# A change to a kernel

A Trainium2 kernel in raw Bass. Each change is traced through the code before it is run; then its result is given, and at the end why.

## The inputs

From the reference program:

~~~python
kernel_name = 'mk_adj_ffn_d2_adj_256_6cd0a5'
~~~

The reference program's inputs, by name, type and shape:

~~~text
x: float32 [4096, 256]
adj: float32 [4096, 4096]
L0_gnn_W: float32 [256, 256]
L0_gnn_B: float32 [256]
L0_ffn_W_in: float32 [256, 1160]
L0_ffn_conv_w: float32 [640, 4]
L0_ffn_conv_b: float32 [640]
L0_ffn_dt_bias: float32 [8]
L0_ffn_A_log: float32 [8]
L0_ffn_D: float32 [8]
L0_ffn_norm_w: float32 [512]
L0_ffn_W_out: float32 [512, 256]
L0_ffn_W_lin: float32 [256, 256]
L0_ffn_b_lin: float32 [256]
L1_gnn_gcn_w: float32 [256, 256]
L1_gnn_gcn_b: float32 [256]
L1_gnn_ln_g: float32 [256]
L1_gnn_ln_b: float32 [256]
L1_gnn_w_in: float32 [256, 1024]
L1_gnn_conv_w: float32 [512, 4]
L1_gnn_conv_b: float32 [512]
L1_gnn_w_xp: float32 [512, 48]
L1_gnn_w_dt: float32 [16, 512]
L1_gnn_b_dt: float32 [512]
L1_gnn_A_log: float32 [512, 16]
L1_gnn_D_skip: float32 [512]
L1_gnn_w_out: float32 [512, 256]
L1_ffn_Wr: float32 [256, 8]
L1_ffn_br: float32 [8]
L1_ffn_W1: float32 [8, 256, 512]
L1_ffn_b1: float32 [8, 512]
L1_ffn_W2: float32 [8, 512, 256]
L1_ffn_b2: float32 [8, 256]
L1_ffn_gamma: float32 [256]
L1_ffn_beta: float32 [256]
~~~

## The kernel

This version passes the check below. Parts that the changes do not touch are left out, as marked.

~~~python
import numpy as np
import concourse.bass as bass
from concourse import mybir
from contextlib import ExitStack
F32 = mybir.dt.float32
U32 = mybir.dt.uint32
ALU = mybir.AluOpType
ACT = mybir.ActivationFunctionType
AX = mybir.AxisListType
N, D, TB = 4096, 256, 512
NB = N // TB
NJ = N // 128
# ... lines 13 to 19 left out
for _name, _n in (("cw0", 24), ("cb0", 6), ("cw1", 16), ("cb1", 4), ("D0", 4), ("nw", 4), ("blin", 2), ("gcnb", 2),
                  ("lng", 2), ("lnb", 2), ("bdt", 4), ("A1", 64), ("D1", 4), ("gamma", 2), ("beta", 2)):
    COLS[_name] = (_at, _n)
    _at += _n
NCOL = _at
HALVED = COLS["D0"][0]
NROW = 256 + 32 + 8
class Line:
# ... lines 28 to 39 stand in the diff
        for after, fn, sem, step in self.ops:
            for s, value in flat(after):
                if seen.get(id(s), 0) < value:
                    seen[id(s)] = value
                    engine.wait_ge(s, value)
# ... lines 45 to 50 stand in the diff
def flat(after):
    for a in after:
        if a is None:
            continue
        if isinstance(a, list):
            yield from flat(a)
        else:
            yield a
class Slot:
    def __init__(self, buf):
        self.buf, self.free = buf, []
class Ring:
    def __init__(self, bufs):
        self.slots, self.at = [Slot(b) for b in bufs], 0
    def take(self):
        s = self.slots[self.at % len(self.slots)]
        self.at += 1
        assert s.free is not None, "the slot has no reader yet"
        over, s.free = s.free, None
        return s, over
def build(nc, t):
    with ExitStack() as ctx:
        def sem(name):
            return ctx.enter_context(nc.semaphore(name))
        def sb(c, name, shape, dt=F32):
            return c.enter_context(nc.sbuf_tensor(name, shape, dt))
        PE, DVE, SCA, POOL, SP = (Line(sem(n)) for n in ("s_pe", "s_dve", "s_act", "s_pool", "s_sp"))
        lanes = {}
        def lane(name):
            if name not in lanes:
                lanes[name] = Lane(sem("d_" + name))
            return lanes[name]
        def mm(out, lhsT, rhs, start, stop, *after, signal=False, skip=False):
            return PE(lambda e: e.matmul(out, lhsT, rhs, start=start, stop=stop, skip_group_check=skip),
                      *after, signal=signal)
        def tr(out, in_, ident, *after, signal=False):
            return PE(lambda e: e.transpose(out, in_, ident), *after, signal=signal)
        table = [None]
        def act(out, in_, func, *after, scale=1.0, bias=0.0, accum=None):
            need = {ACT.Ln: LNEXP, ACT.Exp: LNEXP, ACT.Tanh: TANH, ACT.Gelu: GELU}.get(func)
            if need is not None and table[0] != need:
                table[0] = need
                SCA(lambda e: e.preload_act_table_set(need), signal=False)
            if accum is None:
                return SCA(lambda e: e.activation(out, in_, func, bias=bias, scale=scale), *after)
            return SCA(lambda e: e.activation(out, in_, func, bias=bias, scale=scale, accum_out=accum), *after)
        def tt(line, out, a, b, op, *after):
            return line(lambda e: e.tensor_tensor(out, a, b, op), *after)
        def ts(line, out, a, s1, s2, op0, op1, *after):
            if op1 is None:
                return line(lambda e: e.tensor_scalar(out, a, s1, None, op0), *after)
            return line(lambda e: e.tensor_scalar(out, a, s1, s2, op0, op1), *after)
        def stt(out, a, s, b, op0, op1, *after):
            return DVE(lambda e: e.scalar_tensor_tensor(out, a, s, b, op0, op1), *after)
        def barrier():
            now = [(l.sem, l.count) for l in (PE, DVE, SCA, POOL) if l.count]
            now += [(l.sem, l.count) for l in lanes.values() if not l.sem in raw_sems]
            return now
        P = [ctx.enter_context(nc.psum_tensor(f"ps{i}", [128, 512], F32)) for i in range(8)]
        consts = sb(ctx, "consts", [128, 5, 128])
# ... lines 111 to 117 stand in the diff
        c_tok = SP.dma(lane("consts"), consts[:, :, :], t["consts"])
        k_tok = SP.dma(lane("cols"), cols[:, :], t["cols"])
        k_tok = ts(DVE, cols[:, 0:HALVED], cols[:, 0:HALVED], 0.5, None, ALU.mult, None, k_tok)
        NCH = NB * NJ // 2
        raw_tok = {}
        raw_lanes = [lane(f"raw{i}") for i in range(4)]
        raw_sems = [l.sem for l in raw_lanes]
        def load_raw(g, *after):
            if g >= 2 * NCH:
                return
            ib, q = divmod(g % NCH, NJ // 2)
            raw_tok[g] = SP.dma(raw_lanes[g % 4], raw[g % 4][:, :, :], t["adjT"][ib, :, 2 * q:2 * q + 2, :], *after)
        for g in range(4):
            load_raw(g)
        def layer_norm(take, x, xc, sq, r, x_tok, free):
            m, over = take()
            for k in range(2):
                tok = mm(m.buf[:, :], avg, x[:, k, :], k == 0, k == 1, over, x_tok, c_tok, signal=k == 1)
            sub = tt(DVE, xc[:, :, :], x[:, :, :], m.buf[:, None, :].broadcast_to([128, 2, TB]), ALU.subtract, tok, free)
            m.free = [sub]
            yield
            s = act(sq[:, :, :], xc[:, :, :], ACT.Square, sub, free)
            v, over = take()
            for k in range(2):
                tok = mm(v.buf[:, :], avg, sq[:, k, :], k == 0, k == 1, over, s, signal=k == 1)
            yield
            l = act(r[:, :], v.buf[:, :], ACT.Ln, tok, free, bias=EPS)
            v.free = [l]
            l = act(r[:, :], r[:, :], ACT.Exp, l, scale=-0.5)
            yield
            done[0] = tt(DVE, xc[:, :, :], xc[:, :, :], r[:, None, :].broadcast_to([128, 2, TB]), ALU.mult, l)
        done = [None]
        def run(gen):
# ... lines 151 to 157 stand in the diff
        Wc = sb(cA, "Wc", [128, 4, D])
# ... lines 159 to 173 stand in the diff
        rdA = sb(cA, "rdA", [128, 8, 128])
        E = [sb(cA, f"E{i}", [128, 8, 128]) for i in range(2)]
        xdt = [sb(cA, f"xdt{i}", [128, 512]) for i in range(2)]
        xdec = sb(cA, "xdec", [128, 512])
        bn = sb(cA, "bn", [128, 64])
        cbm = sb(cA, "cbm", [128, 128])
        tmp = sb(cA, "tmp", [128, 512])
        Y2 = sb(cA, "Y2", [128, 4, 512])
        YT = sb(cA, "YT", [128, 4, TB])
        h0 = sb(cA, "hs0", [64, 512])
        hd = sb(cA, "hd", [64, 512])
        w0_tok = SP.dma(lane("W0"), W0[:, :, :], t["W0"])
        rows_tok = SP.dma(lane("rows"), rows[:, :], t["rows"].broadcast_to([128, NROW]))
# ... lines 187 to 189 left out
        ring = Ring(P[2:8])
        take = ring.take
# ... lines 192 to 197 left out
        for m in range(4):
            b, over = take()
            for k in range(2):
                tok = mm(b.buf[:, 0:256], woutT[:, k, m * 128:(m + 1) * 128], YT[:, k, 0:256], k == 0, k == 1,
                         over, wout_tok, wlin_tok, signal=k == 1)
# ... lines 203 to 218 left out
        P_free = [[], []]
        P_tok = [None, None]
        msg1_tok = {}
        def product_a(ib):
            if ib == 0:
                prep_a(0)
                prep_a(1)
            for q in range(NJ // 2):
                g = ib * (NJ // 2) + q
                prep_a(g + 2)
# ... lines 229 to 235 stand in the diff
                            P_tok[d] = tok
                    if l == 0:
                        yield
                w_free[g] = tok
                yield
        x_free = []
        def messages_0(ib, xb, xc, sq, rr, ln):
            x_tok = SP.dma(lane("x" + ln), xb[:, :, :], t["xT"][:, :, ib * TB:(ib + 1) * TB], bufs.get(ln))
            yield from layer_norm(take, xb, xc, sq, rr, x_tok, bufs.get(ln))
            xn = done[0]
            yield
            last = []
            for s in range(4):
                b, over = take()
# ... lines 250 to 256 stand in the diff
            bufs[ln] = last
        bufs = {}
        p = product_a(0)
        second = (cc[:, 0:2, :], cc[:, 2:4, :], cc[:, 4:6, :], th[:, 0, :])
        for pair in range(NB // 2):
            one_, two = messages_0(2 * pair, xb, xc, sq, rr, "a"), messages_0(2 * pair + 1, *second, "b")
            next(one_)
            live = [one_, two]
            while live:
                for gen in list(live):
                    if next(gen, "end") == "end":
                        live.remove(gen)
            for _ in range(8):
                next(p, None)
        run(p)
# ... lines 272 to 286 stand in the diff
            for s in range(4):
                for k in range(2):
# ... lines 289 to 295 stand in the diff
            a = act(av, av, ACT.Ln, a, bias=1.0)
            dt_tok = stt(dt, v, 0.0, av, ALU.max, ALU.add, a)
            dA_tok = tt(DVE, dA.rearrange("p (c h) -> p c h", c=4), dt.rearrange("p (c h) -> p c h", c=4),
                        Abc[:, None, :].broadcast_to([128, 4, 8]), ALU.mult, dt_tok, a_tok)
            yield
            cv = []
            for m in range(6):
                w = 128 if m < 4 else 64
                c0 = 512 + 128 * m if m < 4 else 1024 + 64 * (m - 4)
                b, over = take()
                for k in range(2):
                    tok = mm(b.buf[0:w, :], Win[:, k, c0:c0 + w], xc[:, k, :], k == 0, k == 1, over, signal=k == 1)
                a = act(xbc[0:w, m, 3:TB + 3], b.buf[0:w, :], ACT.Identity, tok, halo_tok)
# ... lines 309 to 315 stand in the diff
                yield
            halo_tok = [POOL(lambda e: e.tensor_copy(xbc[:, 0:4, 0:3], xbc[:, 0:4, TB:TB + 3]), cv),
                        POOL(lambda e: e.tensor_copy(xbc[0:64, 4:6, 0:3], xbc[0:64, 4:6, TB:TB + 3]), cv)]
            for s in range(4):
                b, over = take()
# ... lines 321 to 328 stand in the diff
            tf = free["th"]
            for what, w in ((cc[:, 0:2, :], 128), (cc[:, 2:4, :], 128), (cc[0:64, 4:6, :], 64),
                            (z[:, 0:2, :], 128), (z[:, 2:4, :], 128)):
                a = act(th[0:w, :, :], what, ACT.Tanh, cv, zt, tf)
# ... lines 333 to 348 stand in the diff
                Es, xd = E[s % 2], xdt[s % 2]
                rd = tt(POOL, rdA[:, :, :], tri[:, None, :].broadcast_to([128, 8, 128]),
                        dA[:, 8 * s:8 * s + 8, None].broadcast_to([128, 8, 128]), ALU.mult, dA_tok, rd_free)
                seg = []
                for i in range(2):
                    b, over = take()
                    rd_free = mm(b.buf[:, :], trig, rdA[:, 4 * i:4 * i + 4, :].rearrange("p h l -> p (h l)"), True, True,
                                 over, rd, signal=True)
                    a = act(Es[:, 4 * i:4 * i + 4, :].rearrange("p h l -> p (h l)"), b.buf[:, :], ACT.Exp, rd_free,
                            free.get(("E", s % 2)))
# ... lines 359 to 384 left out
                off = mm(Yo.buf[:, :], cc[0:64, 5, ts_], h0[:, :], True, True, over, h_tok, signal=True)
                Y, over = take()
                for m in range(4):
                    mm(Y.buf[:, m * 128:(m + 1) * 128], cc[:, m, ts_], diagD[:, m, :], m == 0, False, over, dd_tok,
                       skip=True)
                for h in range(8):
                    dia = mm(Y.buf[:, h * 64:(h + 1) * 64], Es[:, h, :], xd[:, h * 64:(h + 1) * 64], False, h == 7,
                             M_tok, xd_tok, signal=h == 7, skip=True)
                free[("E", s % 2)] = dia
                S, over = take()
                st = mm(S.buf[0:64, :], bn[:, :], xdec[:, :], True, True, over, bn_tok, xdec_tok, signal=True)
# ... lines 396 to 402 stand in the diff
                a = tt(DVE, tmp[:, :], tmp[:, :], Y.buf[:, :], ALU.add, a, dia)
# ... lines 404 to 416 stand in the diff
                y3 = ts(DVE, Y2[:, s, :], Y2[:, s, :], rms[:, s:s + 1], None, ALU.mult, None, rms_tok)
                b, over = take()
                for m in range(4):
                    tok = tr(b.buf[:, m * 128:(m + 1) * 128], Y2[:, s, m * 128:(m + 1) * 128], ident, over, y3,
                             signal=m == 3)
                yt = act(YT[:, :, s * 128:(s + 1) * 128], b.buf[:, :].rearrange("p (m l) -> p m l", m=4), ACT.Identity,
                         tok, free.get("YT"))
# ... lines 424 to 426 left out
            free["Y2"] = tok
            for m in range(2):
                b, over = take()
                for k in range(4):
                    tok = mm(b.buf[:, :], Wc[:, k, m * 128:(m + 1) * 128], YT[:, k, :], k == 0, k == 3, over, yt, wc_tok,
                             signal=k == 3)
                x2 = stt(xb[:, m, :], b.buf[:, :], col("blin", m), xb[:, m, :], ALU.add, ALU.add, tok)
                b.free = [x2]
# ... lines 435 to 452 stand in the diff
        raw_free = {}
        def product_b(ib):
            for q in range(NJ // 2):
                g = NCH + ib * (NJ // 2) + q
# ... lines 457 to 463 stand in the diff
                            P_tok[d] = tok
                    if l == 0:
# ... lines 466 to 487 stand in the diff
        w1 = sb(cB, "w1", [128, 2, 1024])
        wxp = sb(cB, "wxp", [128, 4, 48])
        wdt = sb(cB, "wdt", [16, 512])
        wo1 = sb(cB, "wo1", [128, 4, D])
        sums = sb(cB, "sums", [128, 2, NB])
        u = [sb(cB, f"u{i}", [128, 4, TB]) for i in range(2)]
# ... lines 494 to 504 stand in the diff
        x3 = sb(cB, "x3", [128, 2, TB])
# ... lines 506 to 517 stand in the diff
        wo1_tok = SP.dma(lane("wo1"), wo1[:, :, :], t["wo1"], over_a)
        w_tok1 = ts(DVE, w1[:, :, 512:1024], w1[:, :, 512:1024], 0.5, None, ALU.mult, None, w_tok1, over_a)
        A1 = cols[:, COLS["A1"][0]:COLS["A1"][0] + 64]
        a = act(A1, A1, ACT.Exp, k_tok)
        A1_tok = ts(DVE, A1, A1, -1.0, None, ALU.mult, None, a)
        halo1 = [POOL(lambda e: e.memset(xcb[:, :, 0:3], 0.0), over_a)]
        hst_tok = [POOL(lambda e: e.memset(hst[:, :, :], 0.0), over_a)]
# ... lines 525 to 538 stand in the diff
                xn = ts(DVE, hb[:, k, :], hb[:, k, :], col("lng", k), col("lnb", k), ALU.mult, ALU.add, a)
            yield
            cv = []
            for m in range(4):
                b, over = takeb()
                for k in range(2):
                    tok = mm(b.buf[:, :], w1[:, k, m * 128:(m + 1) * 128], hb[:, k, :], k == 0, k == 1, over, xn, w_tok1,
                             signal=k == 1)
                a = act(xcb[:, m, 3:TB + 3], b.buf[:, :], ACT.Identity, tok, halo1)
# ... lines 548 to 558 left out
            for m in range(4):
                b, over = takeb()
                for k in range(2):
                    tok = mm(b.buf[:, :], w1[:, k, 512 + m * 128:640 + m * 128], hb[:, k, :], k == 0, k == 1, over,
                             signal=k == 1)
                zt = act(sz[p][:, m, :], b.buf[:, :], ACT.Identity, tok, fb.get(("sz", p)))
# ... lines 565 to 568 left out
            for i in range(4):
                what = (u[p], sz[p])[i // 2][:, 2 * (i % 2):2 * (i % 2) + 2, :]
                a = act(th1[:, :, :], what, ACT.Tanh, cv, zt, tf)
                a = stt(what, th1[:, :, :], 1.0, what, ALU.add, ALU.mult, a)
                tf = [a]
                if i == 1:
                    u_tok[ib] = a
                if i == 3:
                    sz_tok[ib] = a
            yield
            b, over = takeb()
            for k in range(4):
                tok = mm(b.buf[0:48, :], wxp[:, k, :], u[p][:, k, :], k == 0, k == 3, over, u_tok[ib], wxp_tok,
# ... lines 582 to 589 stand in the diff
                         signal=True)
                v = ts(DVE, dtt[p][:, m, :], b.buf[:, :], col("bdt", m), None, ALU.add, None, tok, fb.get(("dt", p)))
                b.free = [v]
                if m % 2 == 0:
                    yield
                    continue
                what = dtt[p][:, m - 1:m + 1, :]
                a = act(th1[:, :, :], what, ACT.Abs, v, tf)
                a = act(th1[:, :, :], th1[:, :, :], ACT.Exp, a, scale=-1.0)
                a = act(th1[:, :, :], th1[:, :, :], ACT.Ln, a, bias=1.0)
                yield
                dt1_tok[ib] = stt(what, what, 0.0, th1[:, :, :], ALU.max, ALU.add, a)
                tf = [dt1_tok[ib]]
# ... lines 603 to 667 stand in the diff
        out_toks = []
        x3_free = [over_a]
        xs_tok, xn3_tok = {}, {}
        sum_toks = []
        def post_b(ib):
            nonlocal x3_free
            p = ib % 2
            blk = slice(ib * TB, (ib + 1) * TB)
            x_tok = SP.dma(lane("x3"), x3[:, :, :], t["x2"][:, :, blk], x2_tok[ib], x3_free)
            for m in range(2):
                b, over = takeb()
                for k in range(4):
                    tok = mm(b.buf[:, :], wo1[:, k, m * 128:(m + 1) * 128], u[p][:, k, :], k == 0, k == 3, over,
                             gate_tok[ib], wo1_tok, signal=k == 3)
                x_tok = tt(DVE, x3[:, m, :], x3[:, m, :], b.buf[:, :], ALU.add, tok, x_tok)
                b.free = [x_tok]
                yield
            fb[("u", p)] = [tok]
            xs_tok[ib] = SP.dma(lane(f"x3s{ib}"), t["x3"][:, :, blk], x3[:, :, :], x_tok)
            yield from layer_norm(takeb, x3, x3, sq1, r1, [x_tok], [xs_tok[ib]])
            xn = done[0]
            sum_toks.append(DVE(lambda e: e.tensor_reduce(sums[:, :, ib], x3[:, :, :], AX.X, ALU.add), xn))
            xn3_tok[ib] = SP.dma(lane(f"xn3{ib}"), t["xn3"][:, :, blk], x3[:, :, :], xn)
            x3_free = [xn3_tok[ib], sum_toks[-1]]
            yield
# ... lines 693 to 714 stand in the diff
        cC = ExitStack()
        mean = sb(cC, "mean", [128, 2])
        Wr = sb(cC, "Wr", [128, 2, 8])
        br = sb(cC, "br", [1, 8])
        q = sb(cC, "q", [1, 16, 8])
# ... lines 720 to 722 left out
        W2 = sb(cC, "W2", [128, 2, 4, D])
# ... lines 724 to 726 left out
        xn = [sb(cC, f"xn{i}", [128, 2, TB]) for i in range(3)]
# ... lines 728 to 744 left out
        for ib in range(3):
            load_c(ib)
        a = DVE(lambda e: e.tensor_reduce(mean[:, :], sums[:, :, :], AX.X, ALU.add), over_b, sum_toks)
        b, over = takec()
# ... lines 749 to 759 left out
        b.free = [a]
# ... lines 761 to 773 left out
        b, over = takec()
        tok = mm(b.buf[:, 0:2], one[0:1, :], row[11][:, 0:2], True, True, over, a, signal=True)
        tw_tok = DVE(lambda e: e.tensor_copy(tw[:, :], b.buf[:, 0:2]), tok)
        b.free = [tw_tok]
        e_tok = []
        for k in range(2):
# ... lines 780 to 786 left out
            SP.ops.append(([idx_tok], first, ln.sem, 16))
            e_tok.append((ln.sem, ln.count))
            for name, dst, pat in (("b1", b1[:, k, :], "o p m -> p (o m)"), ("W2", W2[:, k, :, :], "o p k f -> p (o k) f"),
# ... lines 790 to 792 left out
                SP.ops.append(([], lambda e, name=name, dst=dst, pat=pat, got=got: e.dma_start(
                    dst, t[name][bass.ds(got["v"], 1)].rearrange(pat)), ln.sem, 16))
                e_tok.append((ln.sem, ln.count))
# ... lines 796 to 833 left out
        for ib in range(NB):
# ... lines 835 to 845 left out
        def _(e):
# ... lines 847 to 849 left out
            for ln in lanes.values():
                e.wait_ge(ln.sem, ln.count)
# ... lines 852 to 863 left out
def kernel(**inputs):
# ... lines 865 to 880 left out
    parts = {
# ... lines 882 to 891 left out
    arrays = {
        "xT": tiles(a["x"].T),
# ... lines 894 to 898 left out
        "Wlin": tiles(a["L0_ffn_W_lin"]), "Wg": tiles(a["L1_gnn_gcn_w"]), "w1": tiles(a["L1_gnn_w_in"]),
# ... lines 900 to 902 left out
        "W2": a["L1_ffn_W2"].reshape(8, 4, 128, 256).transpose(0, 2, 1, 3),
        "b1": a["L1_ffn_b1"].reshape(8, 4, 128).transpose(0, 2, 1),
        "b2": a["L1_ffn_b2"].reshape(8, 2, 128).transpose(0, 2, 1),
    }
    arrays = {"in_" + k: np.ascontiguousarray(v) for k, v in arrays.items()}
# ... lines 908 to 914 stand in the diff
    r = run_bass_kernel_spmd(nc, [arrays], core_ids=[0])
    got = r.results[0]["out_0"]
    return np.ascontiguousarray(got.transpose(2, 1, 0).reshape(N, D))
~~~

## The check

Each version is built for the chip and then run in the instruction-level simulator with its race detector on. The run must end, and the outputs must be finite and agree with the reference within bounds. A version can fail by a data race, a semaphore race, a deadlock, NaN or inf, wrong values, a read of memory that it has not written, or a refusal by the build. The simulator fills memory that was never written with NaN and refuses most reads of bytes that still belong to an earlier tile. The race detector takes semaphore waits and drains, with what follows from them, as order. Queue order serves between TensorE's matmuls and transposes, except in the row-tile case below; on another engine it does not order a compute instruction's write after an earlier compute instruction's read, whatever the distance. It also counts as data races, when nothing orders them, two engines on one PSUM bank and 32-partition quadrant, reads included; two matmuls from different row tiles of one tiling mode into one bank and quadrant; and two Pool instructions in which different Q7 cores both read or both write the same 16 partitions, the cores being counted from each operand's start partition. A wait on an engine's compute instruction covers its earlier compute instructions. Most reads of SBUF or PSUM bytes last written under another tensor's name are refused, padding included.

## Change 1, to the kernel above

~~~diff
--- before.py
+++ after.py
@@ -28,12 +28,12 @@
     def __init__(self, sem):
         self.sem, self.count, self.ops = sem, 0, []
     def __call__(self, fn, *after, signal=True):
-        self.ops.append((list(after), fn, self.sem if signal else None, 1))
+        self.ops.append((list(flat(after)), fn, self.sem if signal else None, 1))
         self.count += signal
         return (self.sem, self.count) if signal else None
     def dma(self, lane, out, in_, *after, **kw):
         lane.count += 16
-        self.ops.append((list(after), lambda e: e.dma_start(out, in_, **kw), lane.sem, 16))
+        self.ops.append((list(flat(after)), lambda e: e.dma_start(out, in_, **kw), lane.sem, 16))
         return (lane.sem, lane.count)
     def play(self, engine):
         seen = {}
@@ -45,6 +45,18 @@
             ins = fn(engine)
             if sem is not None:
                 ins.then_inc(sem, step)
+def weave(*parts):
+    live = [[0, n, g] for g, n in parts]
+    while live:
+        part = min(live, key=lambda p: (p[0] + 1) / p[1])
+        part[0] += 1
+        if next(part[2], "end") == "end":
+            live.remove(part)
+def steps(gen, n):
+    for _ in range(n):
+        if next(gen, "end") == "end":
+            return
+        yield
 class Lane:
     def __init__(self, sem):
         self.sem, self.count = sem, 0
@@ -111,7 +123,7 @@
         ident, tri, trig, avg, one = (consts[:, i, :] for i in range(5))
         cols = sb(ctx, "cols", [128, NCOL])
         raw = [sb(ctx, f"raw{i}", [128, 2, TB]) for i in range(4)]
-        msg2 = sb(ctx, "msg2", [128, NJ, D])
+        msg = sb(ctx, "msg", [128, NJ, D])
         def col(name, i=0, n=1):
             a = COLS[name][0] + i
             return cols[:, a:a + n]
@@ -151,7 +163,6 @@
             for _ in gen:
                 pass
         cA = ExitStack()
-        msg1 = sb(cA, "msg1", [128, NJ, D])
         wgt = [sb(cA, f"wgt{i}", [128, 2, TB]) for i in range(3)]
         W0 = sb(cA, "W0", [128, 2, D])
         Win = sb(cA, "Win", [128, 2, 1160])
@@ -159,15 +170,18 @@
         rows = sb(cA, "rows", [128, NROW])
         Bbc, dtb, Abc = rows[:, 0:256], rows[:, 256:288], rows[:, 288:296]
         diagD = sb(cA, "diagD", [128, 4, 128])
-        xb = sb(cA, "xb", [128, 2, TB])
+        xbs = [sb(cA, f"xb{i}", [128, 2, TB]) for i in range(2)]
+        xb = xbs[0]
         xc = sb(cA, "xc", [128, 2, TB])
         sq = sb(cA, "sq", [128, 2, TB])
         rr = sb(cA, "rr", [128, TB])
         xbc = sb(cA, "xbc", [128, 6, TB + 3])
-        cc = sb(cA, "cc", [128, 6, TB])
+        ccs = [sb(cA, f"cc{i}", [128, 6, TB]) for i in range(2)]
+        cc = ccs[0]
         th = sb(cA, "th", [128, 2, TB])
-        z = sb(cA, "z", [128, 4, TB])
-        sm = sb(cA, "sm", [128, 8, 32])
+        zs = [sb(cA, f"z{i}", [128, 4, TB]) for i in range(2)]
+        sms = [sb(cA, f"sm{i}", [128, 4, 32]) for i in range(2)]
+        mst = sb(cA, "mst", [128, 4, D])
         ecd = sb(cA, "ecd", [128, 3, 4, 8])
         ms = sb(cA, "ms", [128, 4])
         rms = sb(cA, "rms", [128, 4])
@@ -229,7 +243,7 @@
                 for l in range(2):
                     j = 2 * q + l
                     for d in range(2):
-                        tok = mm(P[d][:, :], msg1[:, j, d * 128:(d + 1) * 128], wgt[g % 3][:, l, :], j == 0, j == NJ - 1,
+                        tok = mm(P[d][:, :], msg[:, j, d * 128:(d + 1) * 128], wgt[g % 3][:, l, :], j == 0, j == NJ - 1,
                                  w_tok[g], msg1_tok[j], P_free[d] if j == 0 else None,
                                  signal=(l == 1 and d == 1) or j == NJ - 1)
                         if j == NJ - 1:
@@ -250,7 +264,7 @@
                 for k in range(2):
                     tok = mm(b.buf[:, 0:256], xc[:, k, s * 128:(s + 1) * 128], W0[:, k, :], k == 0, k == 1,
                              over, xn, w0_tok, signal=k == 1)
-                msg1_tok[4 * ib + s] = tt(DVE, msg1[:, 4 * ib + s, :], b.buf[:, 0:256], Bbc, ALU.add, tok, rows_tok)
+                msg1_tok[4 * ib + s] = tt(DVE, msg[:, 4 * ib + s, :], b.buf[:, 0:256], Bbc, ALU.add, tok, rows_tok)
                 b.free = [msg1_tok[4 * ib + s]]
                 last = [tok]
                 yield
@@ -272,15 +286,20 @@
         h_tok, h_read = zero_tok, []
         x2_tok, msg2_tok = {}, {}
         halo_tok = zero_tok
-        free = {"xb": bufs["a"], "xc": bufs["a"], "cc": bufs["b"], "th": bufs["b"]}
-        def mamba_a(ib):
-            nonlocal h_tok, h_read, halo_tok
-            x_tok = SP.dma(lane("xa"), xb[:, :, :], t["xT"][:, :, ib * TB:(ib + 1) * TB], free["xb"])
+        free = {("xb", 0): bufs["a"], "xc": bufs["a"], ("cc", 0): bufs["b"], "th": bufs["b"]}
+        x1_tok, pre_tok = {}, {}
+        def evac_a(ib):
+            p = ib % 2
+            a = SP.dma(lane(f"xb{p}"), xbs[p][:, :, :], t["xT"][:, :, ib * TB:(ib + 1) * TB], free.get(("xb", p)))
             for k in range(2):
-                x_tok = tt(DVE, xb[:, k, :], xb[:, k, :], P[k][:, :], ALU.add, x_tok, P_tok[k])
-                P_free[k] = [x_tok]
-            yield
-            yield from layer_norm(take, xb, xc, sq, rr, x_tok, free["xc"])
+                a = tt(DVE, xbs[p][:, k, :], xbs[p][:, k, :], P[k][:, :], ALU.add, a, P_tok[k])
+                P_free[k] = [a]
+            x1_tok[ib] = a
+        def pre_a(ib):
+            nonlocal halo_tok
+            p = ib % 2
+            xb, cc, z, sm = xbs[p], ccs[p], zs[p], sms[p]
+            yield from layer_norm(take, xb, xc, sq, rr, x1_tok[ib], free["xc"])
             xn = done[0]
             yield
             b, over = take()
@@ -289,7 +308,7 @@
                     tok = mm(b.buf[:, 8 * s:8 * s + 8], xc[:, k, s * 128:(s + 1) * 128], Win[:, k, 1152:1160],
                              k == 0, k == 1, over, xn, win_tok, signal=k == 1)
             v, av, dt, dA = sm[:, 0, :], sm[:, 1, :], sm[:, 2, :], sm[:, 3, :]
-            a = tt(DVE, v, b.buf[:, 0:32], dtb, ALU.add, tok, rows_tok, free.get("sm"))
+            a = tt(DVE, v, b.buf[:, 0:32], dtb, ALU.add, tok, rows_tok, free.get(("sm", p)))
             b.free = [a]
             a = act(av, v, ACT.Abs, a)
             a = act(av, av, ACT.Exp, a, scale=-1.0)
@@ -309,7 +328,7 @@
                 b.free = [a]
                 c = cc[0:w, m, :]
                 a = ts(DVE, c, xbc[0:w, m, 0:TB], col("cw0", 4 * m)[0:w, :], col("cb0", m)[0:w, :],
-                       ALU.mult, ALU.add, a, k_tok, free["cc"])
+                       ALU.mult, ALU.add, a, k_tok, free.get(("cc", p)))
                 for k in range(1, 4):
                     a = stt(c, xbc[0:w, m, k:k + TB], col("cw0", 4 * m + k)[0:w, :], c, ALU.mult, ALU.add, a)
                 cv.append(a)
@@ -321,8 +340,10 @@
                 for k in range(2):
                     tok = mm(b.buf[:, :], xc[:, k, s * 128:(s + 1) * 128], Win[:, k, 0:512], k == 0, k == 1, over,
                              signal=k == 1)
-                zt = act(z[:, s, :], b.buf[:, :], ACT.Identity, tok, free.get("z"))
+                zt = act(z[:, s, :], b.buf[:, :], ACT.Identity, tok, free.get(("z", p)))
                 b.free = [zt]
+                if s == 1:
+                    yield
             free["xc"] = [tok]
             yield
             sil, ztok = [], []
@@ -333,16 +354,24 @@
                 a = stt(what, th[0:w, :, :], 1.0, what, ALU.add, ALU.mult, a)
                 tf = [a]
                 sil.append(a)
+                if what is not z[:, 2:4, :] and len(sil) in (2, 3):
+                    yield
             free["th"] = tf
-            sil_tok = sil[2]
-            z_tok = sil[4]
-            yield
+            pre_tok[ib] = (sil[2], sil[4], dt_tok, dA_tok)
+            yield
+        def ssd_a(ib):
+            nonlocal h_tok, h_read
+            p = ib % 2
+            xb, cc, z, sm = xbs[p], ccs[p], zs[p], sms[p]
+            dt, dA = sm[:, 2, :], sm[:, 3, :]
+            sil_tok, z_tok, dt_tok, dA_tok = pre_tok[ib]
             b, over = take()
             for i, w in enumerate((tri, trig, one)):
                 tok = mm(b.buf[:, 32 * i:32 * i + 32], w, dA, True, True, over, dA_tok, signal=i == 2)
             ecd_tok = act(ecd[:, :, :, :].rearrange("p a c h -> p (a c h)"), b.buf[:, 0:96], ACT.Exp, tok, free.get("ecd"))
             b.free = [ecd_tok]
             ms_tok = []
+            tmp_free = free.get("tmp")
             rd_free = free.get("rdA")
             for s in range(4):
                 ts_ = slice(s * 128, (s + 1) * 128)
@@ -396,7 +425,7 @@
                 free["xdec"], free["bn"] = st, st
                 free[("xdt", s % 2)] = [dia, xdec_tok]
                 a = tt(DVE, tmp[:, :].rearrange("p (h q) -> p h q", h=8), Yo.buf[:, :].rearrange("p (h q) -> p h q", h=8),
-                       ecd[:, 0, s, :, None].broadcast_to([128, 8, 64]), ALU.mult, off, ecd_tok)
+                       ecd[:, 0, s, :, None].broadcast_to([128, 8, 64]), ALU.mult, off, ecd_tok, tmp_free)
                 Yo.free = [a]
                 h_tok = tt(DVE, h0[:, :], hd[:, :], S.buf[0:64, :], ALU.add, st, hd_tok, off)
                 S.free = [h_tok]
@@ -404,13 +433,12 @@
                 Y.free = [a]
                 a = tt(DVE, Y2[:, s, :], tmp[:, :], z[:, s, :], ALU.mult, a, z_tok, free.get("Y2"), wc_tok)
                 a = act(tmp[:, :], Y2[:, s, :], ACT.Square, a, accum=ms[:, s:s + 1])
-                free_tmp = a
+                tmp_free = [a]
                 ms_tok.append(a)
-                DVE(lambda e: e.memset(sm[:, 7, 0:1], 0.0), free_tmp)
-                yield
-            free["cc"], free["z"], free["rdA"] = [dia, off], [a], rd_free
+                yield
+            free[("cc", p)], free[("z", p)], free["rdA"] = [dia, off], [a], rd_free
             free["ecd"] = [st, h_tok, a, xdec_tok]
-            free["sm"] = [rd_free, h_tok]
+            free[("sm", p)] = [rd_free, h_tok]
             a = act(rms[:, :], ms[:, :], ACT.Ln, ms_tok, scale=1.0 / 512, bias=EPS)
             rms_tok = act(rms[:, :], rms[:, :], ACT.Exp, a, scale=-0.5)
             for s in range(4):
@@ -435,18 +463,27 @@
                 yield
             free["YT"] = tok
             x2_tok[ib] = SP.dma(lane(f"x2_{ib}"), t["x2"][:, :, ib * TB:(ib + 1) * TB], xb[:, :, :], x2)
-            yield from layer_norm(take, xb, xc, sq, rr, x2, free["xc"])
+            yield
+            yield from layer_norm(take, xb, Y2[:, 0:2, :], Y2[:, 2:4, :], tmp, x2, [free["Y2"], tmp_free])
             xn = done[0]
-            free["xb"] = [xn, x2_tok[ib]]
-            yield
+            free[("xb", p)] = [xn, x2_tok[ib]]
+            free["tmp"] = [xn]
+            yield
+            a = None
             for s in range(4):
                 b, over = take()
                 for k in range(2):
-                    tok = mm(b.buf[:, 0:256], xc[:, k, s * 128:(s + 1) * 128], Wg[:, k, :], k == 0, k == 1,
+                    tok = mm(b.buf[:, 0:256], Y2[:, k, s * 128:(s + 1) * 128], Wg[:, k, :], k == 0, k == 1,
                              over, xn, wg_tok, signal=k == 1)
-                msg2_tok[4 * ib + s] = act(msg2[:, 4 * ib + s, :], b.buf[:, 0:256], ACT.Identity, tok)
-                b.free = [msg2_tok[4 * ib + s]]
-            free["xc"] = [tok]
+                if ib < NB - 2:
+                    a = act(mst[:, s, :], b.buf[:, 0:256], ACT.Identity, tok, free.get("mst"))
+                else:
+                    a = msg2_tok[4 * ib + s] = act(msg[:, 4 * ib + s, :], b.buf[:, 0:256], ACT.Identity, tok, last_a[0])
+                b.free = [a]
+            free["Y2"] = [tok]
+            if ib < NB - 2:
+                m2_tok[ib] = SP.dma(lane(f"m2_{ib}"), t["m2"][:, 4 * ib:4 * ib + 4, :], mst[:, :, :], a)
+                free["mst"] = [m2_tok[ib]]
             yield
         Wg = W0
         wg_tok = SP.dma(lane("W0"), W0[:, :, :], t["Wg"], bufs["a"], bufs["b"])
@@ -457,7 +494,7 @@
                 for l in range(2):
                     j = 2 * q + l
                     for d in range(2):
-                        tok = mm(P[d][:, :], msg2[:, j, d * 128:(d + 1) * 128], raw[g % 4][:, l, :], j == 0, j == NJ - 1,
+                        tok = mm(P[d][:, :], msg[:, j, d * 128:(d + 1) * 128], raw[g % 4][:, l, :], j == 0, j == NJ - 1,
                                  raw_tok[g], msg2_tok[j], P_free[d] if j == 0 else None,
                                  signal=(l == 1 and d == 1) or j == NJ - 1)
                         if j == NJ - 1:
@@ -466,22 +503,30 @@
                         yield
                 load_raw(g + 4, tok)
                 yield
-        STEPS_A = 34
+        m2_tok, last_a = {}, [None]
+        evac_a(0)
+        p1 = product_a(1)
+        weave((pre_a(0), 14), (p1, 32))
         for ib in range(NB):
-            side = product_a(ib + 1) if ib + 1 < NB else product_b(0)
-            limit = 32 if ib + 1 < NB else 28
-            gone = 0
-            for i, _ in enumerate(mamba_a(ib)):
-                want = min(limit, (i + 1) * limit // STEPS_A)
-                while gone < want:
-                    next(side)
-                    gone += 1
-            while gone < limit:
-                next(side)
-                gone += 1
+            parts = [(ssd_a(ib), 22)]
             if ib + 1 < NB:
-                run(side)
-        run(side)
+                evac_a(ib + 1)
+                parts.append((pre_a(ib + 1), 15))
+            if ib + 2 < NB:
+                parts.append((product_a(ib + 2), 32))
+            elif ib + 2 == NB:
+                last_a[0] = list(P_tok)
+                for b in range(NB - 2):
+                    tok = SP.dma(lane(f"m2_{b}"), msg[:, 4 * b:4 * b + 4, :], t["m2"][:, 4 * b:4 * b + 4, :],
+                                 m2_tok[b], P_tok)
+                    for s in range(4):
+                        msg2_tok[4 * b + s] = tok
+                pb = product_b(0)
+                parts.append((steps(pb, 12), 12))
+            else:
+                parts.append((steps(pb, 16), 16))
+            weave(*parts)
+        run(pb)
         over_a = barrier()
         cA.close()
         cB = ExitStack()
@@ -494,11 +539,12 @@
         sz = [sb(cB, f"sz{i}", [128, 4, TB]) for i in range(2)]
         dtt = [sb(cB, f"dt{i}", [128, 4, TB]) for i in range(2)]
         du = sb(cB, "du", [128, 4, TB])
-        bcr = [sb(cB, f"bc{i}", [128, 2, 2, TB]) for i in range(3)]
-        dAr = Ring([sb(cB, f"dA{i}", [128, 2, TB]) for i in range(2)])
-        dBr = Ring([sb(cB, f"dB{i}", [128, 2, TB]) for i in range(2)])
-        hr = Ring([sb(cB, f"h{i}", [128, 2, TB]) for i in range(2)])
-        hst = sb(cB, "hst", [128, 4, 16])
+        bcr = [sb(cB, f"bc{i}", [128, 4, TB]) for i in range(2)]
+        dBr = Ring([sb(cB, f"dB{i}", [128, TB]) for i in range(4)])
+        hr = Ring([sb(cB, f"h{i}", [128, 4, TB]) for i in range(3)])
+        acc = sb(cB, "acc", [128, 4, TB])
+        Ct = [sb(cB, f"Ct{i}", [128, 4, 48]) for i in range(2)]
+        hst = sb(cB, "hst", [128, 16, 4])
         xcb = sb(cB, "xcb", [128, 4, TB + 3])
         hb = sb(cB, "hb", [128, 2, TB])
         sq1 = sb(cB, "sq1", [128, 2, TB])
@@ -506,12 +552,10 @@
         r1 = sb(cB, "r1", [128, TB])
         th1 = sb(cB, "th1", [128, 2, TB])
         dbc = sb(cB, "dbc", [48, TB])
-        ring_b = Ring(P[2:4])
-        for s, o in zip(ring_b.slots, ring.slots[0:2]):
+        ring_b, dAr, hTr = Ring(P[2:4]), Ring(P[4:6]), Ring(P[6:8])
+        for s, o in zip(ring_b.slots + dAr.slots + hTr.slots, ring.slots):
             s.free = o.free
         takeb = ring_b.take
-        yb = P[4:8]
-        y_free = [o.free for o in ring.slots[2:6]]
         w_tok1 = SP.dma(lane("w1"), w1[:, :, :], t["w1"], over_a)
         wxp_tok = SP.dma(lane("wxp"), wxp[:, :, :], t["wxp"], over_a)
         wdt_tok = SP.dma(lane("wdt"), wdt[:, :], t["wdt"], over_a)
@@ -525,14 +569,16 @@
         SCA(lambda e: e.activation(th1[:, 0, 0:1], cols[:, 0:1], ACT.Identity), over_a)
         fb = {}
         u_tok, sz_tok, dt1_tok, bcs_tok = {}, {}, {}, {}
-        h_prev = {(m, n): hst_tok for m in range(4) for n in range(8)}
+        h_prev = {n: hst_tok for n in range(16)}
+        hb_tok = {}
+        def evac_b(ib):
+            for k in range(2):
+                hb_tok[ib] = act(hb[:, k, :], P[k][:, :], ACT.Relu, P_tok[k], fb.get("hb"), k_tok, bias=col("gcnb", k))
+                P_free[k] = [hb_tok[ib]]
         def pre_b(ib):
             nonlocal halo1
             p = ib % 2
-            for k in range(2):
-                hbt = act(hb[:, k, :], P[k][:, :], ACT.Relu, P_tok[k], fb.get("hb"), k_tok, bias=col("gcnb", k))
-                P_free[k] = [hbt]
-            yield
+            hbt = hb_tok[ib]
             yield from layer_norm(takeb, hb, hb, sq1, r1, hbt, None)
             a = done[0]
             for k in range(2):
@@ -582,8 +628,15 @@
                          signal=k == 3)
             db = act(dbc[:, :], b.buf[0:48, :], ACT.Identity, tok, fb.get("dbc"))
             b.free = [db]
-            bcs_tok[ib] = SP.dma(lane("bcs"), t["bc"][ib], dbc[16:48, :], db)
-            yield
+            bcs_tok[ib] = SP.dma(lane("bcs"), t["bc"][ib], dbc[16:32, :], db)
+            yield
+            b, over = takeb()
+            for s in range(4):
+                tok = tr(b.buf[:, 48 * s:48 * s + 48], dbc[:, s * 128:(s + 1) * 128], ident[0:48, 0:48], over, db,
+                         signal=s == 3)
+            ct_tok[ib] = act(Ct[p][:, :, :].rearrange("p a n -> p (a n)"), b.buf[:, 0:192], ACT.Identity, tok,
+                             fb.get(("Ct", p)))
+            b.free = [ct_tok[ib]]
             for m in range(4):
                 b, over = takeb()
                 tok = mm(b.buf[:, :], wdt[:, m * 128:(m + 1) * 128], dbc[0:16, :], True, True, over, db, wdt_tok,
@@ -603,65 +656,85 @@
                 yield
             fb["dbc"] = [tok, bcs_tok[ib]]
             fb["th"] = tf
-        bc_tok, bc_free = {}, {}
+        bc_tok, bc_free, ct_tok = {}, {}, {}
         def load_bc(i):
-            ib, n = divmod(i, 8)
-            if ib >= NB:
-                return
-            src = t["bc"][ib].rearrange("(w n) s -> w n s", w=2)[:, 2 * n:2 * n + 2, :]
-            toks = []
-            for w in range(2):
-                toks.append(SP.dma(lane(f"bc{w}{i % 3}"), bcr[i % 3][:, w, :, :],
-                                   src[w:w + 1, :, :].broadcast_to([128, 2, TB]), bcs_tok[ib], bc_free.get(i - 3)))
-            bc_tok[i] = toks
+            ib, n = divmod(i, 4)
+            if ib < NB:
+                src = t["bc"][ib][4 * n:4 * n + 4, :].rearrange("(o n) s -> o n s", o=1)
+                bc_tok[i] = SP.dma(lane(f"bc{i % 2}"), bcr[i % 2][:, :, :], src.broadcast_to([128, 4, TB]), bcs_tok[ib],
+                                   bc_free.get(i - 2))
         def scan_b(ib):
             p = ib % 2
-            for k in range(3 if ib == 0 else 0):
-                load_bc(k)
-            if ib:
-                for k in range(3):
-                    load_bc(8 * ib + k)
+            load_bc(4 * ib)
+            load_bc(4 * ib + 1)
             du_tok = {}
             for m in range(4):
-                du_tok[m] = tt(DVE, du[:, m, :], dtt[p][:, m, :], u[p][:, m, :], ALU.mult, dt1_tok[ib], u_tok[ib],
+                du_tok[m] = tt(POOL, du[:, m, :], dtt[p][:, m, :], u[p][:, m, :], ALU.mult, dt1_tok[ib], u_tok[ib],
                                fb.get("du"))
-            for n in range(8):
-                i = 8 * ib + n
-                bc = bcr[i % 3]
+            held = {}
+            acc_tok = fb.get("acc")
+            def gather(n):
+                nonlocal acc_tok
+                hh, h_toks = held.pop(n)
+                new = []
+                for s in range(4):
+                    b, over = hTr.take()
+                    for m in range(4):
+                        tok = tr(b.buf[:, m * 128:(m + 1) * 128], hh.buf[:, m, s * 128:(s + 1) * 128], ident, over,
+                                 h_toks[m], signal=m == 3)
+                    c = Ct[p][:, s, 32 + n:33 + n]
+                    if n == 0:
+                        a = ts(DVE, acc[:, s, :], b.buf[:, :], c, None, ALU.mult, None, tok, ct_tok[ib], acc_tok)
+                    else:
+                        a = stt(acc[:, s, :], b.buf[:, :], c, acc[:, s, :], ALU.mult, ALU.add, tok, acc_tok[s])
+                    b.free = [a]
+                    new.append(a)
+                    yield
+                acc_tok = new
+                hh.free = [tok, h_prev[n]]
+            for n in range(17):
+                if n < 16:
+                    i = 4 * ib + n // 4
+                    hh, over_h = hr.take()
+                    toks = []
+                g = gather(n - 1) if n else iter(())
                 for m in range(4):
-                    dB, over = dBr.take()
-                    db_tok = tt(POOL, dB.buf[:, :, :], du[:, m, None, :].broadcast_to([128, 2, TB]), bc[:, 0, :, :],
-                                ALU.mult, du_tok[m], bc_tok[i], over)
-                    dA_, over = dAr.take()
-                    for j in range(2):
-                        q = 16 * m + 2 * n + j
-                        da_tok = act(dA_.buf[:, j, :], dtt[p][:, m, :], ACT.Exp, dt1_tok[ib], A1_tok, over,
+                    if n < 16:
+                        dB, over = dBr.take()
+                        db_tok = tt(POOL, dB.buf[:, :], du[:, m, :], bcr[i % 2][:, n % 4, :], ALU.mult, du_tok[m],
+                                    bc_tok[i], over)
+                        dA_, over = dAr.take()
+                        q = 16 * m + n
+                        da_tok = act(dA_.buf[:, :], dtt[p][:, m, :], ACT.Exp, dt1_tok[ib], A1_tok, over,
                                      scale=A1[:, q:q + 1])
-                    hh, over = hr.take()
-                    for j in range(2):
-                        s_tok = DVE(lambda e, hh=hh, dA_=dA_, dB=dB, j=j, m=m, n=n: e.tensor_tensor_scan(
-                            hh.buf[:, j, :], dA_.buf[:, j, :], dB.buf[:, j, :], hst[:, m, 2 * n + j:2 * n + j + 1],
-                            ALU.mult, ALU.add), da_tok, db_tok, h_prev[m, n], over)
-                    dB.free, dA_.free = [s_tok], [s_tok]
-                    h_prev[m, n] = [DVE(lambda e, hh=hh, m=m, n=n: e.tensor_copy(
-                        hst[:, m, 2 * n:2 * n + 2], hh.buf[:, :, TB - 1]), s_tok)]
-                    c_ = tt(DVE, hh.buf[:, :, :], hh.buf[:, :, :], bc[:, 1, :, :], ALU.mult, s_tok, bc_tok[i],
-                            h_prev[m, n])
-                    for j in range(2):
-                        tok = mm(yb[m][:, :], ident, hh.buf[:, j, :], n == 0 and j == 0, n == 7 and j == 1,
-                                 c_, y_free[m] if n == 0 and j == 0 else None, signal=j == 1)
-                    hh.free = [tok]
-                    y_tok[m] = tok
+                        s_tok = DVE(lambda e, hh=hh, dA_=dA_, dB=dB, m=m, n=n: e.tensor_tensor_scan(
+                            hh.buf[:, m, :], dA_.buf[:, :], dB.buf[:, :], hst[:, n, m:m + 1],
+                            ALU.mult, ALU.add), da_tok, db_tok, h_prev[n], over_h)
+                        dB.free, dA_.free = [s_tok], [s_tok]
+                        toks.append(s_tok)
+                    next(g, None)
                     yield
-                bc_free[i] = [db_tok, c_]
-                if n < 5:
-                    load_bc(i + 3)
+                run(g)
+                if n < 16:
+                    h_prev[n] = [act(hst[:, n, :], hh.buf[:, :, TB - 1], ACT.Identity, toks)]
+                    held[n] = (hh, toks)
+                    if n % 4 == 3:
+                        bc_free[i] = [db_tok]
+                        if n < 11:
+                            load_bc(i + 2)
             fb["du"] = [db_tok]
             fb[("dt", p)] = [da_tok, du_tok[3]]
+            fb[("Ct", p)] = acc_tok
             for m in range(4):
-                a = stt(u[p][:, m, :], u[p][:, m, :], col("D1", m), yb[m][:, :], ALU.mult, ALU.add, y_tok[m], du_tok[m])
-                y_free[m] = [a]
+                b, over = hTr.take()
+                for s in range(4):
+                    tok = tr(b.buf[:, s * 128:(s + 1) * 128], acc[:, s, m * 128:(m + 1) * 128], ident, over, acc_tok[s],
+                             signal=s == 3)
+                a = stt(u[p][:, m, :], u[p][:, m, :], col("D1", m), b.buf[:, :], ALU.mult, ALU.add, tok, du_tok[m])
+                b.free = [a]
                 g_tok = tt(DVE, u[p][:, m, :], u[p][:, m, :], sz[p][:, m, :], ALU.mult, a, sz_tok[ib])
+                yield
+            fb["acc"] = [tok]
             fb[("sz", p)] = [g_tok]
             gate_tok[ib] = g_tok
         y_tok, gate_tok = {}, {}
@@ -693,22 +766,20 @@
         def chain(*gens):
             for g in gens:
                 yield from g
-        run(pre_b(0))
+        evac_b(0)
+        weave((pre_b(0), 29), (product_b(1), 32))
         for ib in range(NB):
-            parts = []
+            parts = [(scan_b(ib), 74)]
+            sides = []
             if ib >= 1:
-                parts.append(post_b(ib - 1))
+                sides.append(post_b(ib - 1))
             if ib + 1 < NB:
-                parts += [product_b(ib + 1), pre_b(ib + 1)]
-            side = chain(*parts)
-            total = 32 + 33 + 8
-            gone = 0
-            for i, _ in enumerate(scan_b(ib)):
-                want = (i + 1) * total // 31
-                while gone < want:
-                    next(side, None)
-                    gone += 1
-            run(side)
+                evac_b(ib + 1)
+                sides.append(pre_b(ib + 1))
+            parts.append((chain(*sides), 34))
+            if ib + 2 < NB:
+                parts.append((product_b(ib + 2), 34))
+            weave(*parts)
         run(post_b(NB - 1))
         over_b = barrier()
         cB.close()
@@ -908,7 +979,7 @@
     nc = bacc.Bacc("TRN2", target_bir_lowering=False, num_devices=1)
     t = {k[3:]: nc.dram_tensor(k, v.shape, mybir.dt.from_np(v.dtype), kind="ExternalInput").ap()
          for k, v in arrays.items()}
-    for name, shape in (("x2", (128, 2, N)), ("x3", (128, 2, N)), ("xn3", (128, 2, N)), ("bc", (NB, 32, TB))):
+    for name, shape in (("x2", (128, 2, N)), ("x3", (128, 2, N)), ("xn3", (128, 2, N)), ("m2", (128, NJ, D)), ("bc", (NB, 16, TB))):
         t[name] = nc.dram_tensor("tmp_" + name, shape, F32, kind="Internal").ap()
     t["out"] = nc.dram_tensor("out_0", (128, 2, N), F32, kind="ExternalOutput").ap()
     build(nc, t)
~~~

### Trace

1. Hunks in order.
- `Line`: `after` is flattened when an op is appended. `weave` and `steps` are new.
- `msg2` becomes `msg`, and `msg1` goes; the layer-0 product and messages use `msg`.
- `xb`, `cc`, `z`, `sm` become pairs. `mst` is new.
- `mamba_a` splits into `evac_a`, `pre_a` and `ssd_a`, with parity keys in `free`.
- The second layer norm of phase A uses `Y2` and `tmp` as scratch.
- Messages for ib<6 go to DRAM `m2`; those for ib 6 and 7 go straight to `msg`.
- Phase A is driven by `weave`, and `product_b(0)` runs in pieces of 12 and 16 steps.
- Phase B: `dAr` moves to PSUM P[4:6], `hTr` to P[6:8]; `acc`, `Ct`, a new `hst`, one state per step, transposes instead of identity accumulation.
- DRAM `bc` shrinks to 16 rows and `m2` is added.

2. Does early flattening lose a token? The lists passed (`P_free[d]`, `P_tok`, `cv`, `toks`) hold their tokens at call time, and later code rebinds rather than relies on late growth. `SP.ops.append(([idx_tok], ...))` is still flattened in `play`. No wait is lost.

3. Can `msg` be overwritten while layer 0 reads it? `product_a(7)` is woven at ib=5. At ib=6, `last_a[0] = list(P_tok)` holds its last matmuls. The ACT write of `msg[:, 24:28]` waits on `last_a[0]`, and each of the six reloads waits on `m2_tok[b], P_tok`. `m2_tok[0..5]` all exist because `weave` exhausts `ssd_a(5)`.

4. Does `product_b(0)` meet its messages? It yields twice per q. Twelve steps cover j 0..11 (tokens 0..23 set), sixteen more cover j 12..27 (24..27 set by `ssd_a(6)`), and `run(pb)` covers 28..31 after `ssd_a(7)`. `P_free` comes from `evac_a(7)`, called before. That is in order.

5. Scratch of the second norm: `[free["Y2"], tmp_free]` orders it after the last transpose and the last Square. Its `xn` becomes `free["tmp"]`, and the next block's first `tmp` write takes `tmp_free`. `free["Y2"] = [tok]` covers the Wg matmuls. `done[0]` is shared between generators, but it is set and read inside one `next`. Closed.

6. Space in phase B, in bytes. Context: 2560 + 568 + 16384 + 32768 = 52280. cB: w1 8192, wxp 768, wdt 2048, wo1 4096, sums 64, u/sz/dt 49152, du 8192, bcr 16384, dB 8192, h 24576, acc 8192, Ct 1536, hst 256, xcb 8240, hb/sq1/x3 12288, r1 2048, th1 4096, dbc 2048 = 160368. The total is 212648 against about 208 KiB, so about 200 bytes remain. Padding of 32 bytes adds 24. Small constant tensors of the builder could take more; it is tight but fits on the printed lines. Phase A loses 32768 and gains 4096+12288+8192+4096 = 28672, so it shrinks.

7. The ring in phase A has 6 slots, P[2:8], and `take` asserts `s.free is not None`. Formerly one generator took from it during mamba. Now `pre_a(ib+1)` and `ssd_a(ib)` both take. Which slots stay open over a yield? In `layer_norm`, `v, over = take()` and its matmuls are followed by `yield`, and `v.free = [l]` comes only in the next step. So `v` is open from pre step 2 to pre step 3.

8. How many ssd steps fall in between? The keys are (done+1)/n with n = 22 for ssd and 15 for pre. Pre step 2 runs at 2/15 = 0.133 and pre step 3 at 3/15 = 0.200. Ssd steps 3 (0.136) and 4 (0.182) come between. Two ssd steps therefore run while `v.free` is None. Product steps take no ring slot.

9. What do those two steps take? One trip of the s loop shows takes for seg (2), `Y` and `S`, and `Yo` uses its own `over`, which makes 5. The x block is channel-major in `cc` and must become time-major for `xdt`; `bn` is a transposed B, and `cbm` needs a matmul. Those need PSUM, and P[0:2] belong to the product. So a trip takes at least 6, more likely 7 or 8.

10. How many yields does a trip have? Lines 359 to 384 and 424 to 426 are left out. The visible yields of `ssd_a` are 4 (s loop end), 2, 1, 3, 1 and 1 = 12; a yield per transpose trip gives 16. One hidden yield per s trip gives 20, near the constant 22, as `scan_b` has 72 against 74. With one hidden yield, steps 3 and 4 are exactly the whole trip s=1. The sixth take after `v` lands on the slot of `v` with `free` None, and the assertion stops the build. With none hidden it is two trips, which is worse. With two hidden yields, about 5 or 6 takes fall in the window, a borderline case.

11. The reverse case: the `v` of ssd's own norm is open while `pre_a` takes one or two slots per step. No wrap.

12. Phase B scan: `dA_` is the only PSUM input of the scan, `dB` is in SBUF, and both start at partition 0, which is legal. `hst[:, n, :]` is written by ACT after all four scans in `toks`, and read in the next block after `h_prev[n]`. `hh.free = [tok, h_prev[n]]` covers both readers. `gather(n-1)` is exhausted by `run(g)` before `acc_tok[s]` is used again, and n=16 drains `held[15]`.

13. `bcr`: i = 4ib + n//4. At n=3 and 7, `load_bc(i + 2)` waits on `bc_free` of the same slot, whose `db_tok` covers the earlier Pool ops. `Ct` column 32+n matches C in `dbc` rows 32..47. The transposes back give [channel, time] at columns 128s. `ring_b` is taken by one generator at a time, so its two slots suffice. Values agree.

14. Deadlock: every token refers to an op appended earlier, so all queues share one topological order and no cycle can form.

15. Ranking: no race or wrong value stands out. The earliest failure would be during tracing, when the woven norm leaves `v` without a reader over a full ssd trip of a six-slot ring. It rests partly on yields and takes in left-out lines. The narrow phase B space points to the same class. The forecast is a refusal at build.

Verdict before the run: the build refuses it (chance of passing: 40 in 100).

### Result

The version passed the check.

## Why change 1 passed

A near version deadlocked:

~~~text
DeadlockException: Deadlock detected!
simulate(): machine quiescent with 42 timeline(s) still parked — deadlock:
  core 0 I-14852: parked on SemWait { wait: SyncWait { sync_type: semaphore, id: 101, ant_name: Some("s_dve"), wait_mode: sem_ge_imm, wait_value: Some(690), wait_reg: None }, receive_overhead_ns: 8 }
  core 0 I-17052: parked on SemWait { wait: SyncWait { sync_type: semaphore, id: 101, ant_name: Some("s_dve"), wait_mode: sem_ge_imm, wait_value: Some(683), wait_reg: None }, receive_overhead_ns: 8 }
[cut]
~~~

From that version to this one:

~~~diff
--- before.py
+++ after.py
@@ -29,10 +29,10 @@
         self.sem, self.count, self.ops = sem, 0, []
     def __call__(self, fn, *after, signal=True):
-        self.ops.append((list(after), fn, self.sem if signal else None, 1))
+        self.ops.append((list(flat(after)), fn, self.sem if signal else None, 1))
         self.count += signal
         return (self.sem, self.count) if signal else None
     def dma(self, lane, out, in_, *after, **kw):
         lane.count += 16
-        self.ops.append((list(after), lambda e: e.dma_start(out, in_, **kw), lane.sem, 16))
+        self.ops.append((list(flat(after)), lambda e: e.dma_start(out, in_, **kw), lane.sem, 16))
         return (lane.sem, lane.count)
     def play(self, engine):
~~~

The place that could most easily break is the reload of `msg` at `ib + 2 == NB`. `SP.dma(..., m2_tok[b], P_tok)` passes the list `P_tok` itself, and `P_tok[d] = tok` later changes that list in place, in `product_b` of every block. `list(after)` copies only the outer tuple, so `play` would flatten `P_tok` as it stands after the whole program is traced. The reload would then wait for the last phase B product. That product lies behind the first one, whose matmuls wait on `msg2_tok[j]`, the token of this very reload. This is a cycle, and later DMAs issued by SP stand behind it too.

`list(flat(after))` takes the tokens at the call: those of `product_a(7)`, which are the intended readers of `msg`. Each wait then names an operation appended earlier.

The near version differs in exactly these two lines and ended in "Deadlock detected!" with 42 timelines parked. The two waits printed, `s_dve` at 690 and 683, do not name `P_tok`; they are likely downstream of the stuck reload. The deciding rule, that a nested list is read when flattened, comes from the code. The ring assertion that the trace feared did not stop the build.

On a chip. No chip run of this version is shown, and a pass in the simulator leaves that open.

The trace in hindsight. Step 2 met the deciding lines and dismissed them: "later code rebinds rather than relies on late growth". That is false for `P_tok`, whose elements are assigned by `P_tok[d] = tok`. The contrast was printed in one hunk: `last_a[0] = list(P_tok)` makes a copy, while the reload passes `P_tok` bare. Step 3 quoted both and did not ask when the bare list is read. Step 14 reached a true statement, that every token refers to an earlier operation, but named no line for it; it holds only through `flat` at append time.

The forecast itself came from steps 9 and 10. The window of two ssd steps in step 8 is counted correctly, but the takes ("at least 6, more likely 7 or 8") and "one hidden yield per s trip" were guesses, with 5 to 6 takes admitted as borderline. Step 15 then made that guess the verdict. The byte sum in step 6 recounts correctly to 212648 of about 208 KiB, and the build accepted the space, so it gave no ground for a refusal.

To carry over. When a recorder stores wait tokens and replays them later, check for each list passed whether it is changed in place afterwards and whether its contents are taken at the call or at replay. A guessed count of slots or yields should not carry the verdict.
